# A change to a kernel

A Trainium2 kernel in raw Bass. Each change is traced through the code before it is run; then its result is given, and at the end why.

## The inputs

The reference program's inputs, by name, type and shape:

~~~text
x: float32 [2, 1024, 256]
fside_Bx1x1024x16_0: float32 [2, 1, 256, 16]
cond_1024: float32 [2, 256]
L0_cond_W: float32 [256, 256]
L0_cond_fc_bias: float32 [256]
L0_ffn_router_weight: float32 [256, 16]
L0_ffn_gate_up_proj: float32 [16, 256, 256]
L0_ffn_gate_up_proj_bias: float32 [16, 256]
L0_ffn_down_proj: float32 [16, 128, 256]
L0_ffn_down_proj_bias: float32 [16, 256]
~~~

## The kernel

This version passes the check below. Parts that the changes do not touch are left out, as marked.

~~~python
import math
import concourse.bass as bass
from concourse import mybir
from contextlib import ExitStack
FP32 = mybir.dt.float32
FP32R = mybir.dt.float32r
BF16 = mybir.dt.bfloat16
U32 = mybir.dt.uint32
I32 = mybir.dt.int32
ALU = mybir.AluOpType
ACT = mybir.ActivationFunctionType
AX = mybir.AxisListType
ALPHA, LIMIT = 1.702, 7.0
GLU_MAX = LIMIT / (1.0 + math.exp(-ALPHA * LIMIT))
def adaln_moe_ffn(nc, x, fside, cond, cond_w, fc_bias, router_w, gate_up, gate_up_bias, down, down_bias, out):
    P = 128
    B, S, H = x.shape
    R = fside.shape[3]
    E, _, F2 = gate_up.shape
    INTER = F2 // 2
    TOPK = 2
    T = B * S
    NT = T // P
    HC = H // P
    GT = 4
    NG = NT // GT
    GPB = NG // B
    TB = NT // B
    NB = T * TOPK // P + E - 1
    EARLY = 8
    SOON = 16
    CLASSES = 4
    BOUNDS = 5
    LATER = NB - EARLY
    V = CLASSES * E
    PARTS_READ = 3
    PAIRS = -(-NB // 2)
    PAIRS_EARLY = EARLY // 2
    STORES = 4
    YG = 16
    RES = 8
    REGION = T + P
    DUMMY = E * REGION
    XROWS = DUMMY + P
    WCOLS = 1024
    GU_CHUNKS = E * HC * F2 // WCOLS
    CHUNKS = GU_CHUNKS + E * H // WCOLS
    POOL_CHUNKS = 2
    WARM_START, WARM_W, WARM_RANKS, WARM_SIZE, WARM_TABLE, WARM_EXPERTS = 11, 4, 8, 0, 8, 6
    PARTS = ("hi", "lo")
    RW = H + 2
    PAD_ROWS = 4
    SKIP = T * TOPK
    def tiles_of(tensor, t, n):
        return tensor[t // TB].rearrange("(p t) h -> p t h", p=P)[:, t % TB:t % TB + n, :]
    xs = nc.dram_tensor("dispatched", (XROWS, RW), FP32, kind="Internal").ap()
    rs = nc.dram_tensor("pair_results", (T * TOPK, H), FP32, kind="Internal").ap()
    rs_v = rs.rearrange("(b p t k) h -> b p t k h", b=B, p=P, k=TOPK)
    ctx = ExitStack()
    with ctx:
        def sb(name, shape, dt=FP32):
            return ctx.enter_context(nc.sbuf_tensor(name, shape, dt))
        def sem(name):
            return ctx.enter_context(nc.semaphore(name))
        x_sb = sb("x_sb", [P, NT, H])
        fs_nat = sb("fs_nat", [P, B, HC, R])
        fcb = sb("fcb", [P, HC])
        cnd = sb("cnd", [P, B, HC])
        rw = sb("rw", [P, HC, E])
        wgu_raw = sb("wgu_raw", [P, E * HC * F2])
# ... lines 71 to 75 left out
        gub = sb("gub", [P, F2], FP32R)
        bias_of = sb("bias_of", [P, NB], FP32R)
        pick = sb("pick", [V, P])
        dnb = sb("dnb", [P, H], FP32R)
# ... lines 80 to 83 left out
        before = sb("before", [V, V])
        before_e = sb("before_e", [V, V])
        iota_e = sb("iota_e", [P, E])
        ebase = sb("ebase", [P, E])
        iota_blk = sb("iota_blk", [V, NB])
        iota_row = sb("iota_row", [V, NB])
        iota_cnt = sb("iota_cnt", [V, 2, NT])
        late = sb("late", [V, CLASSES + 1])
        of_class = sb("of_class", [V, CLASSES + 1])
        upto = sb("upto", [V, PARTS_READ])
        parts = sb("parts", [V, 2, BOUNDS])
# ... lines 95 to 100 left out
        fsT = room[0:R, 1, :].rearrange("r (b h) -> r b h", b=B)
        fsTs = room[0:R, 2, :].rearrange("r (b h) -> r b h", b=B)
        wT = sb("wT", [P, HC, H])
        weff = sb("weff", [P, B, HC, H])
        cbias = sb("cbias", [P, B, HC])
        yrow = sb("yrow", [P, NT, RW])
# ... lines 107 to 109 left out
        mask = sb("mask", [P, GT, TOPK, E])
        multi = sb("multi", [P, GT, E], BF16)
        gsum = sb("gsum", [P, NG, CLASSES, E], BF16)
        rbase = sb("rbase", [P, GT, E])
        prod = sb("prod", [P, GT, TOPK, E])
# ... lines 115 to 127 left out
        first_size, first_low, first_from, first_to, first_base, first_taken = (first[:, n:n + 1] for n in range(6))
        first_started = sb("first_started", [V, EARLY])
        first_owner = sb("first_owner", [V, EARLY])
        first_row = sb("first_row", [V, EARLY])
        size_low = sb("size_low", [V, 2])
        size, low = size_low[:, 0:1], size_low[:, 1:2]
# ... lines 134 to 138 left out
        rowown = sb("rowown", [V, LATER])
        table = sb("table", [1, 2, NB], I32)
        ends = sb("ends", [1, E], I32)
        wait_early = sb("wait_early", [1, 2], I32)
# ... lines 143 to 146 left out
        second = sb("second", [P, 4])
        idx = sb("idx", [P, NB], U32)
        ygT = {part: sb(f"ygT_{part}", [P, 2, 2, HC, P], FP32R) for part in PARTS}
        glu, up1, act = (room[:, n, :].rearrange("p (b j f) -> p b j f", b=2, j=2) for n in range(3))
# ... lines 151 to 160 left out
        bank = [ctx.enter_context(nc.psum_tensor(f"bank{i}", [P, 512], FP32)) for i in range(8)]
# ... lines 162 to 181 left out
        s_wT_ps = sem("s_wT_ps")
        s_wT = sem("s_wT")
        s_side_ps = sem("s_side_ps")
        s_eb = sem("s_eb")
        s_dummy = sem("s_dummy")
        s_fsT_ps = sem("s_fsT_ps")
        s_fsT = sem("s_fsT")
        s_weff = sem("s_weff")
        s_cbias = sem("s_cbias")
        s_xT_ps = sem("s_xT_ps")
# ... lines 192 to 198 left out
        s_yn = sem("s_yn")
        s_gsum = sem("s_gsum")
        s_rank = sem("s_rank")
        s_slot = sem("s_slot")
# ... lines 203 to 217 left out
        s_tab_ps = sem("s_tab_ps")
        s_table = sem("s_table")
        s_blk_e = sem("s_blk_e")
        s_landed = sem("s_landed")
        s_yg = [sem(f"s_yg{n}") for n in range(YG // 2)]
        s_ygT_ps = sem("s_ygT_ps")
        s_yhi = sem("s_yhi")
        s_ylo = sem("s_ylo")
        s_idx = sem("s_idx")
        s_gu = sem("s_gu")
        s_glu = sem("s_glu")
        s_act = sem("s_act")
        s_actT_ps = sem("s_actT_ps")
        s_ahi = sem("s_ahi")
        s_alo = sem("s_alo")
        s_dn = sem("s_dn")
        s_res = sem("s_res")
        s_stored = [sem(f"s_stored{u}") for u in range(STORES)]
        s_up1 = sem("s_up1")
        s_back = [[sem(f"s_back{g}{h}") for h in range(2)] for g in range(NG)]
        s_score = sem("s_score")
        s_ldif = sem("s_ldif")
        s_sum = sem("s_sum")
        s_out = sem("s_out")
        xT_ps = [bank[c] for c in range(HC)]
        cond_ps = [bank[2 + c] for c in range(HC)]
        lg_ps = bank[4][:, 0:GT * E].rearrange("p (t e) -> p t e", t=GT)
        rank_ps = bank[5][:, 0:GT * E].rearrange("p (t e) -> p t e", t=GT)
        yn_ps = [bank[6 + i][:, :].rearrange("p (t h) -> p t h", t=2) for i in range(2)]
        cnt_ps = bank[5][0:V, 64:64 + NG - 1]
        first_pre_ps = bank[5][0:V, 72:73]
        first_full_ps = bank[5][0:1, 76:77]
        first_row_ps = bank[1][0:1, 0:EARLY]
        first_exp_ps = bank[1][0:1, 8:8 + EARLY]
        first_blk_e_ps = bank[1][:, 16:16 + EARLY]
        first_bias_ps = bank[1][:, 24:24 + EARLY]
        first_taken_ps = bank[1][0:V, 32:33]
        cap_ps = bank[0][0:V, 0:1]
        soon_ps = bank[4][0:1, 132:133]
        pre_ps = bank[4][0:V, 64:65]
        ends_ps = bank[4][0:1, 72:72 + E]
        row_ps = bank[5][0:1, 96:96 + LATER]
        exp_ps = bank[5][0:1, 152:152 + LATER]
        has_ps = bank[5][0:1, 208:208 + PARTS_READ * 2 * (PAIRS - PAIRS_EARLY)].rearrange("p (n b) -> p n b", n=PARTS_READ)
        blk_e_ps = bank[5][:, 360:360 + LATER]
        bias_of_ps = bank[5][:, 416:416 + LATER]
# ... lines 264 to 268 left out
        def need(eng, semaphore, value):
            if value > 0:
                eng.wait_ge(semaphore, value)
        def table_values(engine, row, start, n, top_value):
            return nc.values_load_multi_w_load_instructions(
                row[0:1, start:start + n], engines=[engine], min_val=0, max_val=top_value,
                skip_runtime_bounds_check_because="the table's rows and experts come from counts that sum to "
                                                  "the number of pairs, whatever the inputs")[1]
        halves = [[range(t, t + GT // 2) for t in (g * GT, g * GT + GT // 2)] for g in range(NG)]
        def in_pair(p):
            return min(2, NB - 2 * p)
        SUM_AT = {PAIRS - 5 + n: (n // 2, n % 2) for n in range(NG)}
        STORE_AT = {p + 1: 2 * n for n, p in enumerate(SUM_AT)}
        def chunk(tiles, n):
            gu, dn = tiles
            return gu[:, n * WCOLS:(n + 1) * WCOLS] if n < GU_CHUNKS else \
                dn[:, (n - GU_CHUNKS) * WCOLS:(n - GU_CHUNKS + 1) * WCOLS]
        @block.sync
        def _(sp):
            sp.dma_start(fs_nat[:, :, :, :], fside.rearrange("b a (c p) r -> p (b a) c r", p=P)).then_inc(s_side_in, 16)
            sp.dma_start(w_nat[:, :, :], cond_w.rearrange("(p c) i -> p c i", p=P)).then_inc(s_w_in, 16)
            def load_x(g):
                sp.dma_start(x_sb[:, g * GT:(g + 1) * GT, :], tiles_of(x, g * GT, GT)).then_inc(s_x[g], 16)
            def load_weights(n):
                if n < GU_CHUNKS:
                    e, ne = n * WCOLS // (HC * F2), WCOLS // (HC * F2)
                    sp.dma_start(chunk((wgu_raw, wd_raw), n).rearrange("p (e c f) -> p e (c f)", c=HC, f=F2),
                                 gate_up[e:e + ne, :, :].rearrange("e (p c) f -> p e (c f)", p=P)).then_inc(s_w[n], 16)
                else:
                    e, ne = (n - GU_CHUNKS) * WCOLS // H, WCOLS // H
                    sp.dma_start(chunk((wgu_raw, wd_raw), n).rearrange("p (e h) -> p e h", h=H),
                                 down[e:e + ne, :, :].rearrange("e p h -> p e h")).then_inc(s_w[n], 16)
# ... lines 301 to 330 left out
            sp.wait_ge(s_dummy, 16)
            sp.wait_ge(s_table, 1)
            end_rows = table_values(mybir.EngineType.SP, ends, 0, E, XROWS - P)
            for e in range(E):
                sp.dma_start(xs[bass.ds(end_rows[e], P), :].rearrange("(a b) c -> a b c", b=PAD_ROWS),
                             pad[:, :, :]).then_inc(s_pads, 16)
            def load_blocks(lo, hi):
                rows = table_values(mybir.EngineType.SP, table[0:1, 0, :], lo, hi - lo, XROWS - P)
                for r in range(lo, hi):
                    if r >= YG and r % 4 == 0:
                        sp.wait_ge(s_idx, (r - YG) // 4 + 1)
                    sp.dma_start(yg[:, r % YG, :], xs[bass.ds(rows[r - lo], P), :]).then_inc(s_yg[r % YG // 2], 16)
# ... lines 343 to 345 left out
            def results_stored(n):
                wanted = [sp.value_load(landed[0:1, n, u:u + 1], min_val=16, max_val=32 * -(-PAIRS // STORES))
                          for u in range(STORES)]
                for u in range(STORES):
                    sp.wait_ge(s_stored[u], wanted[u])
            def read_back(g):
                for h in range(2):
                    sp.dma_start(back[g][:, 2 * h:2 * h + 2, :, :],
                                 rs_v[g // GPB][:, (g * GT + 2 * h) % TB:(g * GT + 2 * h) % TB + 2, :, :]).then_inc(s_back[g][h], 16)
# ... lines 355 to 366 left out
        def _(pool):
# ... lines 368 to 374 left out
            def iota(where, **kw):
                return nc.gpsimd.iota(where, allow_small_or_imprecise_dtypes=True, **kw)
# ... lines 377 to 394 left out
            nc.gpsimd.memset(first_parts[:, :, :], 0.0).then_inc(s_const, 1)
            iota(iota_blk[:, :], pattern=[[1, NB]], base=0, channel_multiplier=0).then_inc(s_const, 1)
            iota(iota_row[:, :], pattern=[[P, NB]], base=0, channel_multiplier=0).then_inc(s_const, 1)
            iota(iota_cnt[:, 0, :], pattern=[[P, NT]], base=P - 1, channel_multiplier=0).then_inc(s_const, 1)
            iota(iota_cnt[:, 1, :], pattern=[[P, NT]], base=0, channel_multiplier=0).then_inc(s_const, 1)
# ... lines 400 to 403 left out
            nc.gpsimd.affine_select(out=before_e[:, :], in_=before_e[:, :], compare_op=ALU.is_gt, fill=0.0,
                                    base=0, pattern=[[0, CLASSES], [1, E]], channel_multiplier=-1).then_inc(s_const, 1)
            nc.gpsimd.affine_select(out=late[:, :], in_=late[:, :], compare_op=ALU.is_ge, fill=0.0,
                                    base=0, pattern=[[-E, CLASSES + 1]], channel_multiplier=1).then_inc(s_const, 1)
            for c in range(CLASSES):
                if c:
# ... lines 410 to 468 left out
        def _(act_e):
# ... lines 470 to 474 left out
            nc.scalar.activation(wT[:, :, :], bank[5][:, :].rearrange("p (c h) -> p c h", c=HC),
                                 ACT.Copy).then_inc(s_wT, 1)
            act_e.wait_ge(s_xT_ps, HC)
            nc.scalar.activation(xT[:, 0, 1, :], xT_ps[1][:, :], ACT.Copy).then_inc(s_xT_act, 1)
            def weights_hi(n):
                act_e.wait_ge(s_w[n], 16)
                nc.scalar.activation(chunk((wgu["hi"], wd["hi"]), n), chunk((wgu_raw, wd_raw), n),
                                     ACT.Copy).then_inc(s_whi, 1)
            def gelu(g, oc):
                act_e.wait_ge(s_cond, g * HC + oc + 1)
                if g >= 2 and oc == 0:
                    act_e.wait_ge(s_yn_ps, 2 * (g - 1))
                nc.scalar.activation(yT[:, g % 2, oc, :], cond_ps[oc][:, :], ACT.Gelu,
                                     bias=cbias[:, g // GPB, oc:oc + 1]).then_inc(s_yT, 1)
            def rows_by_token(g):
                for h in range(2):
                    act_e.wait_ge(s_yn_ps, 2 * g + h + 1)
                    t = g * GT + 2 * h
                    nc.scalar.activation(yrow[:, t:t + 2, 0:H], yn_ps[h], ACT.Copy).then_inc(s_yn, 1)
            def copy_xT(g):
                for c in range(HC):
                    act_e.wait_ge(s_xT_ps, g * HC + c + 1)
                    nc.scalar.activation(xT[:, g % 2, c, :], xT_ps[c][:, :], ACT.Copy).then_inc(s_xT_act, 1)
# ... lines 498 to 524 left out
            act_e.wait_ge(s_first_table, 1)
            rows = table_values(mybir.EngineType.Activation, table[0:1, 0, :], 0, EARLY, XROWS - P)
            rows_landed = act_e.value_load(wait_early[0:1, 0:1], min_val=1, max_val=2)
            rows_by_token(3)
# ... lines 529 to 535 left out
            def load_rows(*blocks):
                for r in blocks:
                    act_e.dma_start(yg[:, r, :], xs[bass.ds(rows[r], P), :]).then_inc(s_yg[r // 2], 16)
            def y_hi(p):
                b, n = p % 2, in_pair(p)
                act_e.wait_ge(s_ygT_ps, p + 1)
                need(act_e, s_gu, p - 1)
                nc.scalar.activation(ygT["hi"][:, b, 0:n], ygT_ps[b][:, 0:n], ACT.Copy).then_inc(s_yhi, 1)
            def act_hi(p):
                b, n = p % 2, in_pair(p)
                act_e.wait_ge(s_actT_ps, p + 1)
                need(act_e, s_dn, p - 1)
                nc.scalar.activation(actT["hi"][:, b, 0:n, :], actT_ps[:, 0:n, :], ACT.Copy).then_inc(s_ahi, 1)
            def gelu_sigmoid(p):
                b, n = p % 2, in_pair(p)
                act_e.wait_ge(s_gu, p + 1)
                need(act_e, s_act, p - 1)
                nc.scalar.activation(glu[:, b, 0:n], gu_ps[b][:, 0:n, 0:F2:2],
                                     ACT.Gelu_apprx_sigmoid).then_inc(s_glu, 1)
            def copy_res(p):
                b, n = p % 2, in_pair(p)
                act_e.wait_ge(s_dn, p + 1)
                need(act_e, s_stored[p % STORES], 32 * (p // STORES))
                at = 2 * p % RES
                nc.scalar.activation(res[:, at:at + n, :], dn_ps[b][:, 0:n, :], ACT.Copy).then_inc(s_res, 1)
            def store_sums(t):
                act_e.wait_ge(s_sum, t + 2)
                act_e.dma_start(tiles_of(out, t, 2), x_sb[:, t:t + 2, :]).then_inc(s_out, 16)
# ... lines 564 to 566 left out
            for p in range(PAIRS):
                if p + 1 < PAIRS:
                    y_hi(p + 1)
                if p == 0:
                    load_rows(6, 7)
                    act_e.wait_ge(s_table, 1)
                    rows += table_values(mybir.EngineType.Activation, table[0:1, 0, :], EARLY, SOON - EARLY, XROWS - P)
                    rows_landed = act_e.value_load(wait_early[0:1, 1:2], min_val=1, max_val=2)
                if p >= 3:
# ... lines 576 to 579 left out
                if p == 2:
                    act_e.wait_ge(s_disp[2], 16 * TOPK * GT)
                    act_e.wait_ge(s_rows, rows_landed)
                    load_rows(8, 9, 10, 11)
                elif p in (3, 4):
                    load_rows(2 * p + 6, 2 * p + 7)
                if p in STORE_AT:
                    store_sums(STORE_AT[p])
            copy_res(PAIRS - 3)
            act_hi(PAIRS - 1)
            copy_res(PAIRS - 2)
            copy_res(PAIRS - 1)
            for t in range(2 * len(STORE_AT), NT, 2):
                store_sums(t)
            act_e.wait_ge(s_out, 16 * NT // 2)
        @block.tensor
        def _(pe):
            def warm_up(n, free):
                for _ in range(n):
                    nc.tensor.transpose(free[:, 0:P], ident[:, :], ident[:, :])
            pe.wait_ge(s_ident, 1)
            warm_up(WARM_START, bank[3])
            pe.wait_ge(s_side_in, 16)
            for b in range(B):
                for c in range(HC):
                    last = nc.tensor.transpose(bank[4][0:R, (b * HC + c) * P:(b * HC + c + 1) * P],
                                               fs_nat[:, b, c, :], ident[:, :])
            last.then_inc(s_fsT_ps, 1)
            pe.wait_ge(s_w_in, 16)
            for ic in range(HC):
                for oc in range(HC):
                    last = nc.tensor.transpose(bank[5][:, ic * H + oc * P:ic * H + (oc + 1) * P],
                                               w_nat[:, oc, ic * P:(ic + 1) * P], ident[:, :])
            last.then_inc(s_wT_ps, 1)
            def side_product(b):
                pe.wait_ge(s_fsT, 2)
                for ic in range(HC):
                    last = nc.tensor.matmul(bank[6 + b][:, ic * H:(ic + 1) * H], fsTs[:, b, ic * P:(ic + 1) * P],
                                            fsT[:, b, :], start=True, stop=True)
                last.then_inc(s_side_ps, 1)
            def xT_copied(g, c):
                if g == 0:
                    pe.wait_ge(*((s_xT, 1), (s_xT_act, 1))[c])
                elif g == 1:
                    pe.wait_ge(s_xT, 2 + c)
                else:
                    pe.wait_ge(s_xT_act, 2 + (g - 2) * HC + c)
            def transpose_x(g):
                pe.wait_ge(s_x[g], 16)
                for c in range(HC):
                    if g >= 1:
                        xT_copied(g - 1, c)
                    for q in range(GT):
                        last = nc.tensor.transpose(xT_ps[c][:, q * P:(q + 1) * P],
                                                   x_sb[:, g * GT + q, c * P:(c + 1) * P], ident[:, :])
                    last.then_inc(s_xT_ps, 1)
            def cond_product(g, oc):
                if oc == 0:
                    for c in range(HC):
                        xT_copied(g, c)
                if g >= 1:
                    pe.wait_ge(s_yT, (g - 1) * HC + oc + 1)
                for ic in range(HC):
                    last = nc.tensor.matmul(cond_ps[oc][:, :], weff[:, g // GPB, ic, oc * P:(oc + 1) * P],
                                            xT[:, g % 2, ic, :], start=(ic == 0), stop=(ic == HC - 1))
                last.then_inc(s_cond, 1)
            def logits(g):
                pe.wait_ge(s_yT, (g + 1) * HC)
                if g >= 1:
                    pe.wait_ge(s_lg, g)
                for q in range(GT):
                    for c in range(HC):
                        last = nc.tensor.matmul(lg_ps[:, q, :], yT[:, g % 2, c, q * P:(q + 1) * P], rw[:, c, :],
                                                start=(c == 0), stop=(c == HC - 1))
                last.then_inc(s_lg_ps, 1)
            def y_by_token(g):
                for h in range(2):
                    if g >= 1:
                        pe.wait_ge(s_yn, 2 * (g - 1) + h + 1)
                    for j in range(2):
                        q = 2 * h + j
                        for c in range(HC):
                            last = nc.tensor.transpose(yn_ps[h][:, j, c * P:(c + 1) * P],
                                                       yT[:, g % 2, c, q * P:(q + 1) * P], ident[:, :])
                    last.then_inc(s_yn_ps, 1)
            def expert_counts(column, groups):
                for n, g in enumerate(groups):
                    nc.tensor.matmul(cnt_ps[:, column:column + 1],
                                     gsum[:, g, :, :].rearrange("p c e -> p (c e)"), ones_b[:, 0:1],
                                     start=(n == 0), stop=(n == len(groups) - 1))
            def ranks(g):
                pe.wait_ge(s_gsum, g + 1)
                if g >= 1:
                    pe.wait_ge(s_slot, g)
                    if g == 3:
                        pe.wait_ge(s_fill, 1)
                    expert_counts(g - 1, range(g + 1))
                nc.tensor.matmul(rank_ps, tri[:, :], multi[:, :, :], start=True, stop=False)
                for q in range(GT - 1):
                    n = GT - 1 - q
                    last = nc.tensor.matmul(rank_ps[:, q + 1:GT, :], ones_b[:, :],
                                            multi[:, q:q + 1, :].broadcast_to([P, n, E]),
                                            start=False, stop=(g == 0 and q == GT - 2))
                for j in range(g):
                    last = nc.tensor.matmul(rank_ps, ones_b[:, :], gsum[:, j, 0:1, :].broadcast_to([P, GT, E]),
                                            start=False, stop=(j == g - 1))
                last.then_inc(s_rank, 1)
            def room_for_soon():
                pe.wait_ge(s_fill, 1)
                nc.tensor.matmul(cap_ps, before_e[:, :], fillable[:, :], start=True, stop=True).then_inc(s_cap, 1)
            def first_places():
                pe.wait_ge(s_first_size, 1)
                nc.tensor.matmul(first_pre_ps, before[:, :], first_size, start=True, stop=True)
                nc.tensor.matmul(first_full_ps, of_class[:, 0:1], half[:, 0:1], start=True, stop=True).then_inc(s_first_pre, 1)
            def first_table():
                xT_copied(NG - 1, HC - 1)
                pe.wait_ge(s_first_own, 1)
                nc.tensor.matmul(first_row_ps, ones_f[:, :], first_row[:, :], start=True, stop=True)
                nc.tensor.matmul(first_exp_ps, expert, first_owner[:, :], start=True, stop=True)
                nc.tensor.matmul(first_blk_e_ps, expert.broadcast_to([V, P]), first_owner[:, :], start=True, stop=True)
                nc.tensor.matmul(first_bias_ps, pick[:, :], first_owner[:, :], start=True, stop=True)
                nc.tensor.matmul(first_taken_ps, pick[:, 0:V], first_taken, start=True, stop=True).then_inc(s_first_ps, 1)
            warm_up(WARM_W, bank[3])
            side_product(0)
            transpose_x(0)
            side_product(1)
            pe.wait_ge(s_weff, 1)
            cond_product(0, 0)
            cond_product(0, 1)
            transpose_x(1)
            pe.wait_ge(s_router_in, 16)
            pe.wait_ge(s_weff, B)
            pe.wait_ge(s_const, 39)
            logits(0)
            y_by_token(0)
            cond_product(1, 0)
            ranks(0)
            cond_product(1, 1)
            transpose_x(2)
            logits(1)
            y_by_token(1)
            cond_product(2, 0)
            cond_product(2, 1)
            ranks(1)
            transpose_x(3)
            logits(2)
            y_by_token(2)
            first_places()
            cond_product(3, 0)
            cond_product(3, 1)
            pe.wait_ge(s_first_own, 1)
            ranks(2)
            first_table()
            logits(3)
            room_for_soon()
            y_by_token(3)
            owners = {}
            def load_owners(lo, hi):
                for r, value in enumerate(table_values(mybir.EngineType.PE, table[0:1, 1, :], lo, hi - lo, E - 1), lo):
                    owners[r] = value
            warm_up(WARM_RANKS, bank[3])
            ranks(NG - 1)
            pe.wait_ge(s_first_table, 1)
            load_owners(0, EARLY)
            warm_up(WARM_SIZE, bank[3])
            pe.wait_ge(s_size, 1)
            nc.tensor.matmul(pre_ps, before[:, :], size, start=True, stop=True)
            nc.tensor.matmul(soon_ps, of_class[:, 0:1], soon, start=True, stop=True)
            nc.tensor.matmul(ends_ps, cnt[:, NG - 2:NG - 1], ident[0:V, 0:E], start=True, stop=True).then_inc(s_pre, 1)
            warm_up(WARM_TABLE, bank[3])
            pe.wait_ge(s_own, 1)
            nc.tensor.matmul(row_ps, ones_f[:, :], rowown[:, :], start=True, stop=True)
            nc.tensor.matmul(exp_ps, expert, owner[:, :], start=True, stop=True)
            for n in range(PARTS_READ):
                nc.tensor.matmul(has_ps[:, n, 0:LATER], upto[:, n:n + 1], owner[:, :], start=True, stop=True)
            nc.tensor.matmul(blk_e_ps, expert.broadcast_to([V, P]), owner[:, :], start=True, stop=True)
            nc.tensor.matmul(bias_of_ps, pick[:, :], owner[:, :], start=True, stop=True).then_inc(s_tab_ps, 1)
            TERMS = (("hi", "hi"), ("hi", "lo"), ("lo", "hi"))
            def transpose_y(p):
                pe.wait_ge(s_yg[p % (YG // 2)], 32 * (p // (YG // 2)) + 16 * in_pair(p))
                for j in range(in_pair(p)):
                    for c in range(HC):
                        last = nc.tensor.transpose(ygT_ps[p % 2][:, j, c, :], yg[:, (2 * p + j) % YG, c * P:(c + 1) * P],
                                                   ident[:, :])
                last.then_inc(s_ygT_ps, 1)
            def gate_up_product(p):
                pe.wait_ge(s_ylo, p + 1)
                for j in range(in_pair(p)):
                    e = owners[2 * p + j]
                    nc.tensor.matmul(gu_ps[p % 2][:, j, :],
                                     bias_of[:, 2 * p + j:2 * p + j + 1].broadcast_to([P, P]), gub[:, :],
                                     start=True, stop=False)
                    for c in range(HC):
                        for n, (yp, wp) in enumerate(TERMS):
                            last = nc.tensor.matmul(gu_ps[p % 2][:, j, :], ygT[yp][:, p % 2, j, c, :],
                                                    wgu[wp][:, bass.ds(e * (HC * F2) + c * F2, F2)],
                                                    start=False, stop=(c == HC - 1 and n == len(TERMS) - 1))
                last.then_inc(s_gu, 1)
            def transpose_act(p):
                pe.wait_ge(s_act, p + 1)
                need(pe, s_alo, p)
                for j in range(in_pair(p)):
                    last = nc.tensor.transpose(actT_ps[:, j, :], act[:, p % 2, j, :], ident[:, :])
                last.then_inc(s_actT_ps, 1)
            def down_product(p):
                pe.wait_ge(s_alo, p + 1)
                need(pe, s_res, p - 1)
                for j in range(in_pair(p)):
                    e = owners[2 * p + j]
                    nc.tensor.matmul(dn_ps[p % 2][:, j, :],
                                     bias_of[:, 2 * p + j:2 * p + j + 1].broadcast_to([P, P]), dnb[:, :],
                                     start=True, stop=False)
                    for n, (ap, wp) in enumerate(TERMS):
                        last = nc.tensor.matmul(dn_ps[p % 2][:, j, :], actT[ap][:, p % 2, j, :],
                                                wd[wp][:, bass.ds(e * H, H)],
                                                start=False, stop=(n == len(TERMS) - 1))
                last.then_inc(s_dn, 1)
            warm_up(WARM_EXPERTS, bank[3])
            transpose_y(0)
            pe.wait_ge(s_gub, 32)
            pe.wait_ge(s_wlo, GU_CHUNKS - POOL_CHUNKS)
            pe.wait_ge(s_wlo_pool, 4 * POOL_CHUNKS)
            for p in range(PAIRS):
                if p == PAIRS_EARLY:
                    pe.wait_ge(s_table, 1)
                    pe.wait_ge(s_blk_e, 1)
                if p >= PAIRS_EARLY and p % 4 == 0:
                    load_owners(2 * p, min(2 * p + 8, NB))
                if p + 1 < PAIRS:
                    transpose_y(p + 1)
                gate_up_product(p)
                if p >= 1:
                    transpose_act(p - 1)
                if p == 2:
                    pe.wait_ge(s_wlo, CHUNKS - POOL_CHUNKS)
                    pe.wait_ge(s_dnb, 32)
                if p >= 2:
                    down_product(p - 2)
            down_product(PAIRS - 2)
            transpose_act(PAIRS - 1)
            down_product(PAIRS - 1)
        @block.vector
        def _(dve):
            own_steps = [0]
            def after(ins):
                own_steps[0] += 1
                ins.then_inc(s_v, 1)
                dve.wait_ge(s_v, own_steps[0])
            dve.wait_ge(s_fsT, 1)
            nc.vector.tensor_scalar(fsTs[:, :, :].rearrange("r b (p c) -> r b p c", c=HC),
                                    fsT[:, :, :].rearrange("r b (c p) -> r b p c", c=HC), 1.0 / (H * R), None,
                                    ALU.mult).then_inc(s_fsT, 1)
            def add_side(b):
                dve.wait_ge(s_side_ps, b + 1)
                dve.wait_ge(s_wT, 1)
                nc.vector.tensor_tensor(weff[:, b, :, :], bank[6 + b][:, :].rearrange("p (c h) -> p c h", c=HC),
                                        wT[:, :, :], ALU.add).then_inc(s_weff, 1)
            def split_biases():
                dve.wait_ge(s_eb, 32)
                ups = braw[:, 0, 1:F2:2]
                nc.vector.tensor_scalar(ups, ups, 1.0, None, ALU.add).then_inc(s_ups, 1)
                dve.wait_ge(s_ups, 1)
                nc.vector.tensor_copy(bsplit["hi"][:, :, :], braw[:, :, :]).then_inc(s_bsplit, 1)
                dve.wait_ge(s_bsplit, 1)
                nc.vector.tensor_tensor(bsplit["lo"][:, :, :], braw[:, :, :], bsplit["hi"][:, :, :].bitcast(FP32),
                                        ALU.subtract).then_inc(s_bsplit, 1)
            def weights_lo(*chunks):
                for n in chunks:
                    dve.wait_ge(s_whi, n + 1)
                    nc.vector.tensor_tensor(chunk((wgu["lo"], wd["lo"]), n), chunk((wgu_raw, wd_raw), n),
                                            chunk((wgu["hi"], wd["hi"]), n).bitcast(FP32),
                                            ALU.subtract).then_inc(s_wlo, 1)
            def copy_xT(g):
                for c in range(HC if g else 1):
                    dve.wait_ge(s_xT_ps, g * HC + c + 1)
                    nc.vector.tensor_copy(xT[:, g % 2, c, :], xT_ps[c][:, :]).then_inc(s_xT, 1)
            def choose(g):
                ts = slice(g * GT, (g + 1) * GT)
                dve.wait_ge(s_lg_ps, g + 1)
                nc.vector.tensor_copy(lg[:, ts, :], lg_ps).then_inc(s_lg, 1)
                dve.wait_ge(s_lg, g + 1)
                for t in range(g * GT, (g + 1) * GT):
                    last = nc.vector.max(top[:, t, :], lg[:, t, :])
                after(last)
                if g == NG - 1:
                    nc.vector.tensor_tensor(ldif[:, :], top[:, :, 0], top[:, :, 1], ALU.subtract).then_inc(s_ldif, 1)
                for t in range(g * GT, (g + 1) * GT):
                    last = nc.vector.max_index(topi[:, t, :], top[:, t, :], lg[:, t, :])
                after(last)
                if g >= 1:
                    dve.wait_ge(s_rank, g)
                after(nc.vector.tensor_tensor(
                    mask[:, :, :, :], topi[:, ts, 0:TOPK].unsqueeze(3).broadcast_to([P, GT, TOPK, E]),
                    iota_e[:, :].unsqueeze(1).unsqueeze(1).broadcast_to([P, GT, TOPK, E]), ALU.is_equal))
                after(nc.vector.tensor_tensor(multi[:, :, :], mask[:, :, 0, :], mask[:, :, 1, :], ALU.add))
                with nc.allow_low_precision("counts up to 8 are exact"):
                    nc.vector.tensor_reduce(
                        gsum[:, g, :, :],
                        multi[:, :, :].rearrange("p t e -> p e t").unsqueeze(1).broadcast_to([P, CLASSES, E, GT]),
                        axis=AX.X, op=ALU.add).then_inc(s_gsum, 1)
                nc.vector.tensor_copy(yrow[:, ts, H + 1], topi[:, ts, 1])
            def add_region(g):
                dve.wait_ge(s_rank, g + 1)
                after(nc.vector.tensor_tensor(rbase[:, :, :], rank_ps,
                                              ebase[:, :].unsqueeze(1).broadcast_to([P, GT, E]), ALU.add))
            def write_slots(g):
                ts = slice(g * GT, (g + 1) * GT)
                after(nc.vector.tensor_tensor(prod[:, :, :, :], mask[:, :, :, :],
                                              rbase[:, :, :].unsqueeze(2).broadcast_to([P, GT, TOPK, E]), ALU.mult))
                with nc.allow_low_precision("row numbers are integers below 2^24"):
                    nc.vector.tensor_reduce(slot[:, ts, :], prod[:, :, :, :], axis=AX.X, op=ALU.add).then_inc(s_slot, 1)
            def place(g):
                add_region(g)
                write_slots(g)
            add_side(0)
            copy_xT(0)
            dve.wait_ge(s_bias_in, 16 * (1 + B))
            for b in range(B):
                last = nc.vector.tensor_tensor(cbias[:, b, :], cnd[:, b, :], fcb[:, :], ALU.add)
            last.then_inc(s_cbias, 1)
            add_side(1)
            dve.wait_ge(s_const, 39)
            copy_xT(1)
            choose(0)
            place(0)
            weights_lo(2, 3)
            split_biases()
            choose(1)
            weights_lo(4, 5)
            place(1)
            def blocks_of(column, out):
                after(nc.vector.tensor_copy(cnt[:, column:column + 1], cnt_ps[:, column:column + 1]))
                after(nc.vector.tensor_scalar(over[:, :, :], iota_cnt[:, :, :], cnt[:, column:column + 1], None, ALU.is_lt))
                return nc.vector.tensor_reduce(out, over[:, :, :], axis=AX.X, op=ALU.add)
            after(blocks_of(0, half[:, :]))
            after(nc.vector.tensor_tensor(first_pieces[:, :, :], first_parts[:, :, :],
                                          half[:, :].unsqueeze(1).broadcast_to([V, 2, 2]), ALU.mult))
            nc.vector.tensor_reduce(first[:, 0:2], first_pieces[:, :, :], axis=AX.X, op=ALU.add).then_inc(s_first_size, 1)
            dve.wait_ge(s_first_size, 1)
            after(nc.vector.scalar_tensor_tensor(first_low, first_low, float(P), row0, ALU.mult, ALU.add))
            choose(2)
            dve.wait_ge(s_first_pre, 1)
            nc.vector.tensor_scalar(wait_early[:, 0:1], first_full_ps, float(EARLY), 1.0, ALU.is_lt, ALU.add)
            after(nc.vector.tensor_copy(first_from, first_pre_ps))
            nc.vector.tensor_tensor(first_to, first_from, first_size, ALU.add)
            nc.vector.scalar_tensor_tensor(first_base, first_from, float(-P), first_low, ALU.mult, ALU.add)
            nc.vector.tensor_scalar(first_taken, first_from, -1.0, float(EARLY), ALU.mult, ALU.add)
            after(nc.vector.tensor_scalar(first_started[:, :], iota_blk[:, 0:EARLY], first_from, None, ALU.is_ge))
            nc.vector.scalar_tensor_tensor(first_taken, first_taken, 0.0, first_size, ALU.max, ALU.min)
            after(nc.vector.scalar_tensor_tensor(first_owner[:, :], iota_blk[:, 0:EARLY], first_to, first_started[:, :],
                                                 ALU.is_lt, ALU.mult))
            nc.vector.scalar_tensor_tensor(first_row[:, :], iota_row[:, 0:EARLY], first_base, first_owner[:, :],
                                           ALU.add, ALU.mult).then_inc(s_first_own, 1)
            weights_lo(6)
            place(2)
            dve.wait_ge(s_first_ps, 1)
            nc.vector.tensor_scalar(table[0:1, 0, 0:EARLY], first_row_ps, float(DUMMY), None, ALU.add).then_inc(s_rows, 1)
            nc.vector.tensor_copy(blk_e[:, 0:EARLY], first_blk_e_ps)
            nc.vector.tensor_copy(bias_of[:, 0:EARLY], first_bias_ps)
            nc.vector.tensor_copy(early, first_taken_ps)
            nc.vector.tensor_copy(table[0:1, 1, 0:EARLY], first_exp_ps).then_inc(s_first_table, 1)
            after(blocks_of(1, bounds[:, 2:4]))
            nc.vector.tensor_scalar(fillable[:, :], to_half, early, 0.0, ALU.subtract, ALU.max).then_inc(s_fill, 1)
            weights_lo(7)
            choose(3)
            dve.wait_ge(s_cap, 1)
            dve.wait_ge(s_fill, 1)
            after(nc.vector.tensor_scalar(room_left[:, :], cap_ps, -1.0, float(SOON - EARLY), ALU.mult, ALU.add))
            after(nc.vector.scalar_tensor_tensor(soon, room_left[:, :], 0.0, fillable[:, :], ALU.max, ALU.min))
            nc.vector.scalar_tensor_tensor(to_half, early, soon, half[:, 1:2], ALU.add, ALU.max)
            dve.wait_ge(s_rank, NG)
            after(nc.vector.tensor_copy(cnt[:, 2:3], cnt_ps[:, 2:3]))
            after(nc.vector.tensor_scalar(over[:, 1, :], iota_cnt[:, 1, :], cnt[:, 2:3], None, ALU.is_lt))
            after(nc.vector.tensor_reduce(all_blocks, over[:, 1, :], axis=AX.X, op=ALU.add))
            after(nc.vector.tensor_tensor(pieces[:, :, :], parts[:, :, :],
                                          bounds[:, :].unsqueeze(1).broadcast_to([V, 2, BOUNDS]), ALU.mult))
            nc.vector.tensor_reduce(size_low[:, :], pieces[:, :, :], axis=AX.X, op=ALU.add).then_inc(s_size, 1)
            dve.wait_ge(s_size, 1)
            after(nc.vector.scalar_tensor_tensor(low, low, float(P), row0, ALU.mult, ALU.add))
            add_region(3)
            dve.wait_ge(s_pre, 1)
            after(nc.vector.tensor_copy(cexc[:, :], pre_ps))
            nc.vector.tensor_tensor(cinc[:, :], cexc[:, :], size, ALU.add)
            nc.vector.scalar_tensor_tensor(base[:, :], cexc[:, :], float(-P), low, ALU.mult, ALU.add)
            after(nc.vector.tensor_scalar(started[:, :], iota_blk[:, 0:LATER], cexc[:, 0:1], None, ALU.is_ge))
            after(nc.vector.scalar_tensor_tensor(owner[:, :], iota_blk[:, 0:LATER], cinc[:, 0:1], started[:, :],
                                                 ALU.is_lt, ALU.mult))
            nc.vector.scalar_tensor_tensor(rowown[:, :], iota_row[:, 0:LATER], base[:, 0:1], owner[:, :],
                                           ALU.add, ALU.mult).then_inc(s_own, 1)
            write_slots(3)
            nc.vector.tensor_scalar(wait_early[:, 1:2], soon_ps, float(SOON - EARLY), 1.0, ALU.is_lt, ALU.add)
            dve.wait_ge(s_tab_ps, 1)
            nc.vector.tensor_scalar(table[0:1, 0, EARLY:], row_ps, float(DUMMY), None, ALU.add)
            nc.vector.tensor_tensor(ends[:, :], ends_ps, ebase[0:1, :], ALU.add)
            nc.vector.tensor_copy(table[0:1, 1, EARLY:], exp_ps).then_inc(s_table, 1)
            nc.vector.tensor_copy(bias_of[:, EARLY:], bias_of_ps)
            nc.vector.tensor_copy(blk_e[:, EARLY:], blk_e_ps).then_inc(s_blk_e, 1)
            def stored_blocks():
                after(nc.vector.tensor_reduce(
                    filled[:, :, :], has_ps.rearrange("p n (i u s) -> p n u i s", u=STORES, s=2)[:, :, :, :, 0],
                    axis=AX.X, op=ALU.add))
                after(nc.vector.tensor_scalar(filled[:, :, :], filled[:, :, :], 32.0, 32.0 * PAIRS_EARLY / STORES,
                                              ALU.mult, ALU.add))
                nc.vector.tensor_copy(landed[:, :, 0:STORES - 1], filled[:, :, 0:STORES - 1])
                nc.vector.tensor_scalar(landed[:, :, STORES - 1:], filled[:, :, STORES - 1:],
                                        16.0 * sum(in_pair(p) for p in range(STORES - 1, PAIRS, STORES)), None,
                                        ALU.min).then_inc(s_landed, 1)
            def y_lo(p):
                b, n = p % 2, in_pair(p)
                dve.wait_ge(s_yhi, p + 1)
                nc.vector.tensor_tensor(ygT["lo"][:, b, 0:n], ygT_ps[b][:, 0:n], ygT["hi"][:, b, 0:n].bitcast(FP32),
                                        ALU.subtract).then_inc(s_ylo, 1)
            def act_lo(p):
                b, n = p % 2, in_pair(p)
                dve.wait_ge(s_ahi, p + 1)
                nc.vector.tensor_tensor(actT["lo"][:, b, 0:n, :], actT_ps[:, 0:n, :],
                                        actT["hi"][:, b, 0:n, :].bitcast(FP32), ALU.subtract).then_inc(s_alo, 1)
            def result_rows(p):
                at, end = 2 * p, min(2 * p + 4, NB)
                rows = yg[:, at % YG:at % YG + end - at, :]
                after(nc.vector.tensor_tensor(second[:, 0:end - at], rows[:, :, H + 1], blk_e[:, at:end], ALU.is_equal))
                nc.vector.tensor_tensor(idx[:, at:end], second[:, 0:end - at], rows[:, :, H], ALU.add).then_inc(s_idx, 1)
            def activate(p):
                b, n = p % 2, in_pair(p)
                dve.wait_ge(s_glu, p + 1)
                nc.vector.tensor_scalar(up1[:, b, 0:n], gu_ps[b][:, 0:n, 1:F2:2], 1.0 - LIMIT, 1.0 + LIMIT,
                                        ALU.max, ALU.min).then_inc(s_up1, 1)
                dve.wait_ge(s_up1, p + 1)
                need(dve, s_actT_ps, p - 1)
                nc.vector.scalar_tensor_tensor(act[:, b, 0:n], glu[:, b, 0:n], GLU_MAX, up1[:, b, 0:n],
                                               ALU.min, ALU.mult).then_inc(s_act, 1)
            def add_results(g, h):
                tokens = halves[g][h]
# ... lines 1013 to 1045 left out
_INS = ["x", "fside_Bx1x1024x16_0", "cond_1024", "L0_cond_W", "L0_cond_fc_bias", "L0_ffn_router_weight",
        "L0_ffn_gate_up_proj", "L0_ffn_gate_up_proj_bias", "L0_ffn_down_proj", "L0_ffn_down_proj_bias"]
def kernel(**inputs):
# ... lines 1049 to 1053 left out
    for name in _INS:
        a = np.ascontiguousarray(inputs[name])
        arrays[f"in_{name}"] = a
        args.append(nc.dram_tensor(f"in_{name}", a.shape, mybir.dt.from_np(a.dtype), kind="ExternalInput").ap())
    shape = inputs["x"].shape
    out = nc.dram_tensor("out", shape, FP32, kind="ExternalOutput").ap()
# ... lines 1060 to 1063 left out
~~~

## The check

Each version is built for the chip and then run in the instruction-level simulator with its race detector on. The run must end, and the outputs must be finite and agree with the reference within bounds. A version can fail by a data race, a semaphore race, a deadlock, NaN or inf, wrong values, a read of memory that it has not written, or a refusal by the build. The simulator fills memory that was never written with NaN and refuses most reads of bytes that still belong to an earlier tile. The race detector takes semaphore waits and drains, with what follows from them, as order. Queue order serves between TensorE's matmuls and transposes, except in the row-tile case below; on another engine it does not order a compute instruction's write after an earlier compute instruction's read, whatever the distance. It also counts as data races, when nothing orders them, two engines on one PSUM bank and 32-partition quadrant, reads included; two matmuls from different row tiles of one tiling mode into one bank and quadrant; and two Pool instructions in which different Q7 cores both read or both write the same 16 partitions, the cores being counted from each operand's start partition. A wait on an engine's compute instruction covers its earlier compute instructions. Most reads of SBUF or PSUM bytes last written under another tensor's name are refused, padding included.

## Change 1, to the kernel above

~~~diff
--- before.py
+++ after.py
@@ -34,6 +34,7 @@
     LATER = NB - EARLY
     V = CLASSES * E
     PARTS_READ = 3
+    MIDDLE = 28
     PAIRS = -(-NB // 2)
     PAIRS_EARLY = EARLY // 2
     STORES = 4
@@ -46,7 +47,7 @@
     GU_CHUNKS = E * HC * F2 // WCOLS
     CHUNKS = GU_CHUNKS + E * H // WCOLS
     POOL_CHUNKS = 2
-    WARM_START, WARM_W, WARM_RANKS, WARM_SIZE, WARM_TABLE, WARM_EXPERTS = 11, 4, 8, 0, 8, 6
+    WARM_START, WARM_SIDE, WARM_W, WARM_RANKS, WARM_TABLE, WARM_EXPERTS = 6, 3, 4, 8, 8, 6
     PARTS = ("hi", "lo")
     RW = H + 2
     PAD_ROWS = 4
@@ -239,6 +240,7 @@
         s_ldif = sem("s_ldif")
         s_sum = sem("s_sum")
         s_out = sem("s_out")
+        side_ps = [bank[6], bank[5]]
         xT_ps = [bank[c] for c in range(HC)]
         cond_ps = [bank[2 + c] for c in range(HC)]
         lg_ps = bank[4][:, 0:GT * E].rearrange("p (t e) -> p t e", t=GT)
@@ -605,6 +607,7 @@
                     last = nc.tensor.transpose(bank[4][0:R, (b * HC + c) * P:(b * HC + c + 1) * P],
                                                fs_nat[:, b, c, :], ident[:, :])
             last.then_inc(s_fsT_ps, 1)
+            warm_up(WARM_SIDE, bank[3])
             pe.wait_ge(s_w_in, 16)
             for ic in range(HC):
                 for oc in range(HC):
@@ -613,8 +616,10 @@
             last.then_inc(s_wT_ps, 1)
             def side_product(b):
                 pe.wait_ge(s_fsT, 2)
+                if b == 1:
+                    pe.wait_ge(s_wT, 1)
                 for ic in range(HC):
-                    last = nc.tensor.matmul(bank[6 + b][:, ic * H:(ic + 1) * H], fsTs[:, b, ic * P:(ic + 1) * P],
+                    last = nc.tensor.matmul(side_ps[b][:, ic * H:(ic + 1) * H], fsTs[:, b, ic * P:(ic + 1) * P],
                                             fsT[:, b, :], start=True, stop=True)
                 last.then_inc(s_side_ps, 1)
             def xT_copied(g, c):
@@ -702,13 +707,12 @@
             warm_up(WARM_W, bank[3])
             side_product(0)
             transpose_x(0)
-            side_product(1)
             pe.wait_ge(s_weff, 1)
             cond_product(0, 0)
             cond_product(0, 1)
             transpose_x(1)
+            side_product(1)
             pe.wait_ge(s_router_in, 16)
-            pe.wait_ge(s_weff, B)
             pe.wait_ge(s_const, 39)
             logits(0)
             y_by_token(0)
@@ -718,6 +722,7 @@
             transpose_x(2)
             logits(1)
             y_by_token(1)
+            pe.wait_ge(s_weff, B)
             cond_product(2, 0)
             cond_product(2, 1)
             ranks(1)
@@ -741,7 +746,6 @@
             ranks(NG - 1)
             pe.wait_ge(s_first_table, 1)
             load_owners(0, EARLY)
-            warm_up(WARM_SIZE, bank[3])
             pe.wait_ge(s_size, 1)
             nc.tensor.matmul(pre_ps, before[:, :], size, start=True, stop=True)
             nc.tensor.matmul(soon_ps, of_class[:, 0:1], soon, start=True, stop=True)
@@ -801,13 +805,15 @@
             pe.wait_ge(s_wlo_pool, 4 * POOL_CHUNKS)
             for p in range(PAIRS):
                 if p == PAIRS_EARLY:
-                    pe.wait_ge(s_table, 1)
                     pe.wait_ge(s_blk_e, 1)
-                if p >= PAIRS_EARLY and p % 4 == 0:
-                    load_owners(2 * p, min(2 * p + 8, NB))
                 if p + 1 < PAIRS:
                     transpose_y(p + 1)
                 gate_up_product(p)
+                if p == PAIRS_EARLY - 1:
+                    pe.wait_ge(s_table, 1)
+                    load_owners(EARLY, MIDDLE)
+                elif p == MIDDLE // 2 - 1:
+                    load_owners(MIDDLE, NB)
                 if p >= 1:
                     transpose_act(p - 1)
                 if p == 2:
@@ -832,7 +838,7 @@
             def add_side(b):
                 dve.wait_ge(s_side_ps, b + 1)
                 dve.wait_ge(s_wT, 1)
-                nc.vector.tensor_tensor(weff[:, b, :, :], bank[6 + b][:, :].rearrange("p (c h) -> p c h", c=HC),
+                nc.vector.tensor_tensor(weff[:, b, :, :], side_ps[b][:, :].rearrange("p (c h) -> p c h", c=HC),
                                         wT[:, :, :], ALU.add).then_inc(s_weff, 1)
             def split_biases():
                 dve.wait_ge(s_eb, 32)
@@ -873,11 +879,17 @@
                     iota_e[:, :].unsqueeze(1).unsqueeze(1).broadcast_to([P, GT, TOPK, E]), ALU.is_equal))
                 after(nc.vector.tensor_tensor(multi[:, :, :], mask[:, :, 0, :], mask[:, :, 1, :], ALU.add))
                 with nc.allow_low_precision("counts up to 8 are exact"):
-                    nc.vector.tensor_reduce(
-                        gsum[:, g, :, :],
-                        multi[:, :, :].rearrange("p t e -> p e t").unsqueeze(1).broadcast_to([P, CLASSES, E, GT]),
-                        axis=AX.X, op=ALU.add).then_inc(s_gsum, 1)
+                    sums = nc.vector.tensor_reduce(gsum[:, g, 0, :], multi[:, :, :].rearrange("p t e -> p e t"),
+                                                   axis=AX.X, op=ALU.add)
+                if g == 0:
+                    sums.then_inc(s_gsum, 1)
+                else:
+                    after(sums)
+                    all_classes(g).then_inc(s_gsum, 1)
                 nc.vector.tensor_copy(yrow[:, ts, H + 1], topi[:, ts, 1])
+            def all_classes(g):
+                return nc.vector.tensor_copy(gsum[:, g, 1:CLASSES, :],
+                                             gsum[:, g, 0:1, :].broadcast_to([P, CLASSES - 1, E]))
             def add_region(g):
                 dve.wait_ge(s_rank, g + 1)
                 after(nc.vector.tensor_tensor(rbase[:, :, :], rank_ps,
@@ -902,6 +914,8 @@
             copy_xT(1)
             choose(0)
             place(0)
+            dve.wait_ge(s_gsum, 1)
+            after(all_classes(0))
             weights_lo(2, 3)
             split_biases()
             choose(1)
~~~

### Trace

1. Diff, hunk by hunk.
   - New constant `MIDDLE = 28`.
   - Warm-up counts change: `WARM_SIZE` (0) goes, `WARM_SIDE` (3) comes, `WARM_START` goes from 11 to 6.
   - `side_ps = [bank[6], bank[5]]` moves the second side product from bank 7 to bank 5.
   - A warm-up into bank 3 follows the fsT transposes.
   - `side_product(1)` gains `pe.wait_ge(s_wT, 1)` and writes `side_ps[b]`.
   - `side_product(1)` moves behind `transpose_x(1)`.
   - `pe.wait_ge(s_weff, B)` moves from before `logits(0)` to before `cond_product(2, 0)`.
   - `warm_up(WARM_SIZE, ...)` is removed.
   - The owner loads become two: 8..27 after `gate_up_product(3)` and 28..NB-1 after `gate_up_product(13)`. The `s_table` wait moves with the first.
   - `add_side` reads `side_ps[b]`.
   - `choose` reduces into class 0 of `gsum` and copies to classes 1..3; for g = 0 the copy comes after `place(0)`.

2. Shapes. Four groups of 4 tiles give NT = 16 and T = 2048. HC = 2 banks of transposes and one 512-column bank per side product give H = 256. B = 2 and GPB = 2. The layout `lg_ps` 0:64 followed by `pre_ps` at 64 fits E = 16, so V = 64, NB = 32 + 15 = 47, PAIRS = 24 and LATER = 39. A bank holds 512 fp32, so `side_ps[1]` fits with 2 × 256 columns.

3. Warm-ups. Does the new one hit live data in bank 3? At that point nothing but the first warm-up has written bank 3, and no engine reads it before `cond_product(0, 1)` rewrites it with `start=True`. Only TensorE is involved, and matmuls complete in order. `ident` is already waited for by `s_ident`. `WARM_SIZE` was 0 and its only use in the fully printed tensor block is removed. Closed.

4. Bank 5, first tenant. TensorE transposes w_nat into bank 5 and increments `s_wT_ps`; ScalarE reads it with `nc.scalar.activation(wT[:, :, :], bank[5]...).then_inc(s_wT, 1)`. Can `side_product(1)` overwrite or collide with that read? The added `if b == 1: pe.wait_ge(s_wT, 1)` stands before the first matmul, and the increment rides on the ScalarE instruction itself. Closed by that line.

5. Bank 5, next tenant. VectorE reads `side_ps[1]` in `add_side(1)` after `s_side_ps >= 2`. The next TensorE write to bank 5 is `ranks(0)`. `logits(0)` writes bank 4, `y_by_token(0)` banks 6 and 7, `cond_product(1, 0)` bank 2. With `s_weff >= 2` gone from this stretch, what orders `ranks(0)` after `add_side(1)`? `pe.wait_ge(s_gsum, 1)`: that increment is on the reduce in `choose(0)`, which VectorE issues after `add_side(1)`, and a wait on a compute instruction covers the engine's earlier compute instructions. The Trainium skill's PSUM page asks for guarding by bank and quadrant, and this does so. Closed.

6. Bits of bank 5. Both 256-column matmuls are single ones with `start=True, stop=True`. The second clears bits of the bank, but the first accumulates nothing further. `ranks(0)` begins with `start=True` over columns 0:64. Closed.

7. Banks 6 and 7. `y_by_token(0)` writes both. Bank 6 was read by `add_side(0)`, covered by the retained `pe.wait_ge(s_weff, 1)`. Bank 7 has no earlier tenant in the printed code. Closed.

8. weff for b = 1. `cond_product(g, oc)` reads `weff[:, g // GPB]`: g = 0, 1 read index 0, g = 2, 3 index 1. The first read of index 1 is `cond_product(2, 0)`, directly behind the moved `pe.wait_ge(s_weff, B)`. Other needs of this stretch: bank 4 for `logits(0)` held the fsT transposes, whose evacuation is covered by `s_fsT >= 2`; the constants by `s_const >= 39`; yT by `s_yT >= 2`. Closed.

9. Does the move form a cycle? VectorE runs `add_side(0)`, `copy_xT(0)`, cbias, `add_side(1)`, `copy_xT(1)`. `add_side(1)` now waits for TensorE through `cond_product(0, *)` and `transpose_x(1)`. These need `s_weff` 1, `s_xT` 1 and `s_xT_act` 1. The first two come from VectorE before `add_side(1)`, the third from ScalarE after `s_xT_ps >= 2`. `s_x[1]` is a load. `copy_xT(1)` then needs `s_xT_ps` 3 and 4, already issued. `logits(0)` needs the gelus, which need cbias, also before `add_side(1)`. No cycle.

10. fsT and fsTs live in `room` and are read later now. The printed other tenants `glu`, `up1`, `act` are written only in the expert loop. Lines 95 to 100 are left out, so another tenant cannot be traced.

11. `gsum`. For g = 0 the reduce writes class 0 and increments `s_gsum` to 1. Does `ranks(0)` read the unwritten classes? `expert_counts` is under `if g >= 1` and `range(0)` is empty, so it reads only `multi`. `ranks(1)` waits for `s_gsum >= 2`, and reads all 64 columns of groups 0 and 1. On VectorE, `dve.wait_ge(s_gsum, 1)` orders class 0 before the copy, `after(all_classes(0))` completes it, and `choose(1)` follows. For g >= 1, `after(sums)` orders the read of class 0 and the copy carries the increment. No NaN can be read here.

12. Shapes and legality. `gsum[:, g, 0:1, :]` is [128,1,16], broadcast to [128,3,16], matching `gsum[:, g, 1:4, :]`. Source and destination bytes are disjoint. The reduce sees [128,16,4] into [128,16], still inside `allow_low_precision`. `all_classes` is a nested function defined before the first call of `choose`. Each instruction gets one increment. TensorE never reads the classes of group 0 while the late copy writes them. `after` counts its own `s_v` steps; all three later groups add one, group 0 one. Closed.

13. Reuse of `multi`: `choose(g+1)` waits `s_rank >= g+1` before rewriting mask and multi, and `after` waits in between finish the reduce's read. Closed.

14. Owners. Pair 0..3 use 0..7 from `load_owners(0, EARLY)`. After `gate_up_product(3)` 8..27 arrive; pair 4 uses 8, 9. Pair 13 uses 26, 27; then `MIDDLE // 2 - 1` = 13 loads 28..46; pair 14 uses 28, 29; pair 23 uses 46 only. `down_product(p - 2)` always uses older keys. Closed.

15. Does the earlier `s_table` wait block? Its increment sits in VectorE code before any `y_lo`, and `gate_up_product(0)` already needed `s_ylo >= 1`. It is satisfied. The table row is written before that increment, and `bias_of[:, 8:]` is first read at p = 4, after the retained `s_blk_e` wait. Closed.

16. Registers. Twenty values are loaded at once, with up to six older owners still to be used; before it was eight at a time. SP already loads E = 16 end rows in one call. The Trainium skill does not say how many registers an engine has, so a refusal here is a residual risk, not a finding.

17. Weighing. No fault follows from the printed lines. The riskiest new access is the second side product in bank 5, closed by `pe.wait_ge(s_wT, 1)` before and `pe.wait_ge(s_gsum, 1)` after. Residual doubts are register pressure and the unseen tenants of `room`. The forecast is a pass.

Verdict before the run: it passes the check (chance of passing: 86 in 100).

### Result

The version passed the check.

## Why change 1 passed

A near version failed with a data race:

~~~text
PsumBankConflict: PSUM bank conflict (core 0): PE WRITE(bank7) and the earlier DVE READ(bank7) both use PSUM bank 7, partitions 0-31, and nothing orders them: the earlier instruction is DVE instruction #6 and engine PE is only synchronized with DVE instructions through #5.
Prior Instruction I-3687 : DVE TensorTensor wait:S[s_wT]>=1 out=[dt.float32@weff_set+512:[[1024, 128], [1, 512]]] in=[dt.float32@bank7_set:[[512, 128], [1, 512]], dt.float32@wT_set:[[512, 128], [1, 512]]] op=AluOpType.add  update:S[s_weff]++1
[cut]
~~~

From that version to this one:

~~~diff
--- before.py
+++ after.py
@@ -241,4 +241,5 @@
         s_sum = sem("s_sum")
         s_out = sem("s_out")
+        side_ps = [bank[6], bank[5]]
         xT_ps = [bank[c] for c in range(HC)]
         cond_ps = [bank[2 + c] for c in range(HC)]
@@ -616,6 +617,8 @@
             def side_product(b):
                 pe.wait_ge(s_fsT, 2)
+                if b == 1:
+                    pe.wait_ge(s_wT, 1)
                 for ic in range(HC):
-                    last = nc.tensor.matmul(bank[6 + b][:, ic * H:(ic + 1) * H], fsTs[:, b, ic * P:(ic + 1) * P],
+                    last = nc.tensor.matmul(side_ps[b][:, ic * H:(ic + 1) * H], fsTs[:, b, ic * P:(ic + 1) * P],
                                             fsT[:, b, :], start=True, stop=True)
                 last.then_inc(s_side_ps, 1)
@@ -836,5 +839,5 @@
                 dve.wait_ge(s_side_ps, b + 1)
                 dve.wait_ge(s_wT, 1)
-                nc.vector.tensor_tensor(weff[:, b, :, :], bank[6 + b][:, :].rearrange("p (c h) -> p c h", c=HC),
+                nc.vector.tensor_tensor(weff[:, b, :, :], side_ps[b][:, :].rearrange("p (c h) -> p c h", c=HC),
                                         wT[:, :, :], ALU.add).then_inc(s_weff, 1)
             def split_biases():
~~~

The place where this most easily breaks is the moved second side product. `side_product(1)` now runs after `transpose_x(1)`, and `pe.wait_ge(s_weff, B)` stands only before `cond_product(2, 0)`, so neither holds back `y_by_token(0)`, which writes banks 6 and 7 with no `s_yn` wait at g = 0.

In the near version the product was still in `bank[6 + b]`, bank 7 for b = 1. The message names the pair's reader: a DVE add into `weff_set+512`, which is `add_side(1)`, VectorE instruction 6. TensorE was synchronized only through 5. By count, 5 is the second `cbias` add, likely reached through the gelus and `s_yT`. The PE write is likely the transposes into `yn_ps[1]`.

Here `side_ps = [bank[6], bank[5]]` takes that read out of bank 7. Bank 5 is safe on both sides. `pe.wait_ge(s_wT, 1)` places the product after ScalarE's read of the weight transposes. The next writer, `ranks(0)`, waits for `s_gsum` 1, incremented in `choose(0)`, which VectorE issues after `add_side(1)`.

The deciding rule is the check's: two engines on one bank and quadrant need an order. The Trainium skill's PSUM page reports the same collision on the chip.

The trace in hindsight. The forecast was right. Steps 4, 5 and 7 decided it: bank 5 is ordered before and after the product, and bank 7 has no other printed tenant. The trace did not name what `side_ps` prevents, namely `y_by_token(0)` meeting `add_side(1)` in bank 7, though step 5 lists banks 6 and 7 for that call. Step 10 left the tenants of `room` open on left-out lines, and step 16 left the twenty-value owner load open. The pass settles both for the check: no race on `fsT` or `fsTs`, and no refusal over registers.

To carry over. When a TensorE product is moved later and the wait on its VectorE reader is moved past other work, list every PSUM bank written between the product and the wait. For each bank shared with that reader, find a wait that covers the reader's own instruction, not merely an earlier one on that engine.
